# A change to a kernel

A Trainium2 kernel in Tile for eight cores. Each change is traced through the code before it is run; then its result is given, and at the end why.

## The inputs

From the reference program:

~~~python
kernel_name = 'mk_early_fusion_d1_tok_img1024_r4_c20d71'
~~~

The reference program's inputs, by name, type and shape, before any split over the cores:

~~~text
x: bfloat16 [64, 3, 112, 112]
txt: bfloat16 [64, 32, 256]
L0_tok_W1: bfloat16 [768, 256]
L0_tok_b1: bfloat16 [256]
L0_tok_W2: bfloat16 [256, 256]
L0_tok_b2: bfloat16 [256]
L0_attn_w_attn: bfloat16 [768, 256]
L0_attn_w_proj: bfloat16 [256, 256]
L0_ffn_ln1_w: bfloat16 [256]
L0_ffn_ln1_b: bfloat16 [256]
L0_ffn_ln2_w: bfloat16 [256]
L0_ffn_ln2_b: bfloat16 [256]
L0_ffn_attn_gate_w: bfloat16 [256, 8]
L0_ffn_q_w: bfloat16 [8, 256, 128]
L0_ffn_q_b: bfloat16 [8, 128]
L0_ffn_k_w: bfloat16 [256, 128]
L0_ffn_k_b: bfloat16 [128]
L0_ffn_v_w: bfloat16 [256, 128]
L0_ffn_v_b: bfloat16 [128]
L0_ffn_o_w: bfloat16 [8, 128, 256]
L0_ffn_o_b: bfloat16 [8, 256]
L0_ffn_rel_table: bfloat16 [129, 128]
L0_ffn_ff_gate_w: bfloat16 [256, 16]
L0_ffn_ff_w1: bfloat16 [16, 256, 128]
L0_ffn_ff_b1: bfloat16 [16, 128]
L0_ffn_ff_w2: bfloat16 [16, 128, 256]
L0_ffn_ff_b2: bfloat16 [16, 256]
~~~

## The kernel

This version passes the check below.

~~~python
import math
import concourse.bass as bass
import concourse.tile as tile
from concourse import mybir
from concourse.masks import make_identity
BF = mybir.dt.bfloat16
F32 = mybir.dt.float32
AF = mybir.ActivationFunctionType
ALU = mybir.AluOpType
AX = mybir.AxisListType
NI = 8
T = 81
NT = NI * T
D = 256
P = 108
NTILE = NT // P
EPS = 1e-5
SHIFT = 80.0
def input_shard_spec():
    return {
        "x": (("core_a", "core_b", "hbm"), None, None, None),
        "txt": (("core_a", "core_b", "hbm"), None, None),
    }
def kernel(tc: tile.TileContext, ins: dict, outs: list) -> None:
    nc = tc.nc
    out = outs[0]
    W = {k: v for k, v in ins.items()}
    with (
        tc.tile_pool(name="const", bufs=1) as cp,
        tc.tile_pool(name="work", bufs=2) as wp,
        tc.tile_pool(name="ps2", bufs=2, space=bass.MemoryType.PSUM) as pp2,
        tc.tile_pool(name="ps1", bufs=4, space=bass.MemoryType.PSUM) as pp1,
    ):
        ecm = tc.tile_pool(name="early", bufs=1)
        ep = ecm.__enter__()
        def ps_pair(dt=F32):
            return pp2.tile([128, 2, 512], F32, name="pair")
        def ps_one(shape, dt=F32):
            return pp1.tile(shape, dt, name="one")
        xs = ep.tile([56, 3, 16, 112], BF, name="xs")
        xap = ins["x"][:, :, :, :].rearrange("b c (gh py) w -> b gh c (py w)", py=16)
        for c in range(3):
            nc.sync.dma_start(
                out=xs[:, c].rearrange("p a w -> p (a w)"),
                in_=xap[:, :, c, :],
            )
        w1 = ep.tile([128, 6, D], BF, name="w1")
        nc.scalar.dma_start(out=w1[:], in_=W["L0_tok_W1"][:, :].rearrange("(kc p) d -> p kc d", p=128))
        wa = ep.tile([128, 6, D], BF, name="wa")
        nc.scalar.dma_start(out=wa[:], in_=W["L0_attn_w_attn"][:, :].rearrange("(oc p) c -> p oc c", p=128))
        wpn = ep.tile([128, 2, D], BF, name="wpn")
        nc.scalar.dma_start(out=wpn[:], in_=W["L0_attn_w_proj"][:, :].rearrange("(oc p) c -> p oc c", p=128))
        vrow = ep.tile([38, 128], BF, name="vrow")
        nc.vector.memset(vrow[:], 0.0)
        o = 0
        VOFF = {}
        for nm, n in (("L0_tok_b1", 2), ("L0_ffn_ln1_w", 2), ("L0_ffn_ln1_b", 2), ("L0_ffn_ln2_w", 2),
                      ("L0_ffn_ln2_b", 2), ("L0_ffn_q_b", 8), ("L0_ffn_k_b", 1), ("L0_ffn_v_b", 1), ("L0_ffn_ff_b1", 16)):
            a = W[nm]
            src = a[:, :] if len(a.shape) == 2 else a[:].rearrange("(n p) -> n p", p=128)
            nc.gpsimd.dma_start(out=vrow[o:o + n, :], in_=src)
            VOFF[nm] = o
            o += n
        w2 = ep.tile([128, 2, D], BF, name="w2")
        nc.sync.dma_start(out=w2[:], in_=W["L0_tok_W2"][:, :].rearrange("(kc p) d -> p kc d", p=128))
        base = ep.tile([P, NTILE, D], BF, name="base")
        b2 = W["L0_tok_b2"]
        nc.sync.dma_start(
            out=base[:].rearrange("p j d -> p (j d)").rearrange("p (j d) -> p j d", d=D),
            in_=b2[:].rearrange("(o j d) -> o j d", o=1, j=1).to_broadcast([P, NTILE, D]),
        )
        for i in range(NI):
            t0, t1 = i * T + 49, (i + 1) * T
            while t0 < t1:
                j = t0 // P
                te = min(t1, (j + 1) * P)
                s = t0 - (i * T + 49)
                nc.sync.dma_start(out=base[t0 - j * P:te - j * P, j, :], in_=ins["txt"][i, s:s + te - t0, :])
                t0 = te
        qw = cp.tile([128, 8, 2, 128], BF, name="qw")
        for c in range(2):
            nc.sync.dma_start(out=qw[:, :, c, :], in_=W["L0_ffn_q_w"][:, :, :].rearrange("e (c p) h -> c p e h", p=128)[c])
        kw = cp.tile([128, 2, 128], BF, name="kw")
        nc.sync.dma_start(out=kw[:], in_=W["L0_ffn_k_w"][:, :].rearrange("(c p) h -> p c h", p=128))
        vw = cp.tile([128, 2, 128], BF, name="vw")
        nc.sync.dma_start(out=vw[:], in_=W["L0_ffn_v_w"][:, :].rearrange("(c p) h -> p c h", p=128))
        agw = cp.tile([128, 2, 8], BF, name="agw")
        nc.sync.dma_start(out=agw[:], in_=W["L0_ffn_attn_gate_w"][:, :].rearrange("(c p) h -> p c h", p=128))
        fgw = cp.tile([128, 2, 16], BF, name="fgw")
        nc.sync.dma_start(out=fgw[:], in_=W["L0_ffn_ff_gate_w"][:, :].rearrange("(c p) h -> p c h", p=128))
        rt = cp.tile([128, 2, 128], BF, name="rt")
        nc.sync.dma_start(out=rt[:, 0, :], in_=W["L0_ffn_rel_table"][0:128, :])
        nc.sync.dma_start(out=rt[0:1, 1, :], in_=W["L0_ffn_rel_table"][128:129, :])
        ow = cp.tile([128, 8, D], BF, name="ow")
        nc.sync.dma_start(out=ow[:], in_=W["L0_ffn_o_w"][:, :, :].rearrange("e h d -> h e d"))
        ob = cp.tile([8, D], BF, name="ob")
        nc.sync.dma_start(out=ob[:], in_=W["L0_ffn_o_b"][:, :])
        fb2 = cp.tile([16, D], BF, name="fb2")
        nc.sync.dma_start(out=fb2[:], in_=W["L0_ffn_ff_b2"][:, :])
        fw1 = cp.tile([128, 16, 2, 128], BF, name="fw1")
        for c in range(2):
            nc.sync.dma_start(out=fw1[:, :, c, :], in_=W["L0_ffn_ff_w1"][:, :, :].rearrange("e (c p) h -> c p e h", p=128)[c])
        fw2 = cp.tile([128, 16, D], BF, name="fw2")
        nc.sync.dma_start(out=fw2[:], in_=W["L0_ffn_ff_w2"][:, :, :].rearrange("e h d -> h e d"))
        ident = cp.tile([128, 128], BF, name="ident")
        make_identity(nc, ident[:])
        eps_t = cp.tile([128, 1], F32, name="eps_t")
        nc.vector.memset(eps_t[:], EPS)
        shift_t = cp.tile([128, 1], F32, name="shift_t")
        nc.vector.memset(shift_t[:], -SHIFT)
        ones = cp.tile([128, 1], BF, name="ones")
        nc.vector.memset(ones[:], 1.0)
        pm = cp.tile([128, 2], F32, name="pm")
        pmf = ep.tile([128, 2, 4, 32], BF, name="pmf")
        nc.gpsimd.memset(pmf[:], 0.0)
        for par in range(2):
            nc.gpsimd.tensor_copy(
                pmf[:, par, :, par * 16:par * 16 + 16],
                ident[:].rearrange("p (b r) -> p b r", r=32)[:, :, par * 16:par * 16 + 16],
            )
        nc.vector.reduce_sum(pm[:], pmf[:].rearrange("p a b r -> p a (b r)"), axis=AX.X)
        nc.vector.tensor_scalar_mul(pm[:], pm[:], 0.25)
        E = cp.tile([T, 16, T], BF, name="E")
        dk = ep.tile([T, T], F32, name="dk")
        nc.gpsimd.iota(dk[:], pattern=[[-1, T]], base=0, channel_multiplier=1, allow_small_or_imprecise_dtypes=True)
        dkm = ep.tile([T, T], F32, name="dkm")
        nc.gpsimd.tensor_scalar_min(dkm[:], dk[:], 0.0)
        c01 = ep.tile([T, T], BF, name="c01")
        nc.gpsimd.memset(c01[:], 1.0)
        nc.gpsimd.affine_select(out=c01[:], in_=c01[:], pattern=[[1, T]], compare_op=ALU.is_ge, fill=0.0, base=0, channel_multiplier=-1)
        HORD = []
        for r in range(4):
            for m in range(2):
                for par in range(2):
                    HORD.append(8 * m + 2 * r + par)
        for idx, h in enumerate(HORD):
            slope = 2.0 ** (-0.5 * (h + 1))
            nc.scalar.activation(E[:, idx, :], dkm[:], AF.Exp, scale=slope)
        nc.gpsimd.tensor_tensor(E[:], E[:], c01[:].rearrange("k (o q) -> k o q", o=1).to_broadcast([T, 16, T]), ALU.mult)
        sel = cp.tile([16, 16, 128], BF, name="sel")
        nc.gpsimd.tensor_copy(sel[:], ident[:16, :16].rearrange("p (e o) -> p e o", o=1).to_broadcast([16, 16, 128]))
        vT = cp.tile([128, 38], F32, name="vT")
        tp = ps_one([128, 38], BF)
        nc.tensor.transpose(tp[:], vrow[:], ident[:38, :38])
        nc.vector.tensor_copy(vT[:], tp[:])
        def vec(nm, i=0):
            return vT[:, VOFF[nm] + i:VOFF[nm] + i + 1]
        waT = cp.tile([128, 2, 768], BF, name="waT")
        for c in range(2):
            tp = ps_one([128, 768], BF)
            for oc in range(6):
                nc.tensor.transpose(tp[:, oc * 128:(oc + 1) * 128], wa[:, oc, c * 128:(c + 1) * 128], ident[:])
            nc.vector.tensor_copy(waT[:, c, :], tp[:])
        wpT = cp.tile([128, 2, D], BF, name="wpT")
        tp = ps_one([128, 2, D], BF)
        for c in range(2):
            for oc in range(2):
                nc.tensor.transpose(tp[:, c, oc * 128:(oc + 1) * 128], wpn[:, oc, c * 128:(c + 1) * 128], ident[:])
        nc.vector.tensor_copy(wpT[:], tp[:])
        SC = 128.0 ** -0.5
        R = cp.tile([128, 161 + 47], BF, name="R")
        rbe = cp.tile([128, 2], F32, name="rbe")
        tp = ps_one([128, 2, 128], BF)
        nc.tensor.transpose(tp[:, 0, :], rt[:, 0, :], ident[:])
        nc.tensor.transpose(tp[:, 1, 0:1], rt[0:1, 1, :], ident[0:1, 0:1])
        nc.vector.tensor_scalar_mul(rbe[:, 0:1], tp[:, 0, 0:1], SC)
        nc.vector.tensor_scalar_mul(rbe[:, 1:2], tp[:, 1, 0:1], SC)
        nc.vector.tensor_scalar_mul(R[:, 16:144], tp[:, 0, :], SC)
        nc.vector.tensor_copy(R[:, 0:16], rbe[:, 0:1].to_broadcast([128, 16]))
        nc.vector.tensor_copy(R[:, 144:208], rbe[:, 1:2].to_broadcast([128, 64]))
        vbd = ep.tile([128, 8, 8], BF, name="vbd")
        nc.vector.memset(vbd[:], 0.0)
        nc.vector.tensor_copy(vbd[:].rearrange("p a b -> p (a b)")[:, 0:64:9], vec("L0_ffn_v_b").to_broadcast([128, 8]))
        b1d = ep.tile([128, 16, 16], BF, name="b1d")
        nc.vector.memset(b1d[:], 0.0)
        o1 = VOFF["L0_ffn_ff_b1"]
        nc.vector.tensor_copy(b1d[:].rearrange("p a b -> p (a b)")[:, 0:256:17], vT[:, o1:o1 + 16])
        nb1 = cp.tile([128, 16], F32, name="nb1")
        nc.vector.tensor_scalar_mul(nb1[:], vT[:, o1:o1 + 16], -1.0)
        Cm = cp.tile([8, D], BF, name="Cm")
        C2 = cp.tile([16, D], BF, name="C2")
        def build_consts():
            ps = ps_one([8, D])
            for e in range(8):
                nc.tensor.matmul(ps[:], vbd[:, e, :], ow[:, e, :], start=(e == 0), stop=(e == 7))
            nc.vector.tensor_tensor(Cm[:], ps[:], ob[:], ALU.add)
            ps = ps_one([16, D])
            for e in range(16):
                nc.tensor.matmul(ps[:], b1d[:, e, :], fw2[:, e, :], start=(e == 0), stop=(e == 15))
            nc.vector.tensor_tensor(C2[:], ps[:], fb2[:], ALU.add)
        pT = ep.tile([128, 6, 392], BF, name="pT")
        xr = ep.tile([56, 3, 7, 16, 16], BF, name="xr")
        for c in range(3):
            nc.vector.tensor_copy(xr[:, c], xs[:, c].rearrange("p py (gw px) -> p gw py px", gw=7))
            tp = ps_one([128, 2, 392], BF)
            for hf in range(2):
                for gw in range(7):
                    nc.tensor.transpose(
                        tp[:, hf, gw * 56:(gw + 1) * 56],
                        xr[:, c, gw, hf * 8:(hf + 1) * 8, :].rearrange("p a b -> p (a b)"),
                        ident[:56, :56],
                    )
            if c == 1:
                nc.scalar.copy(pT[:, 2 * c:2 * c + 2, :], tp[:])
            else:
                nc.vector.tensor_copy(pT[:, 2 * c:2 * c + 2, :], tp[:])
        sT = ep.tile([128, 2, NI, T], BF, name="sT")
        nc.gpsimd.memset(sT[:], 0.0)
        for dh in range(2):
            ps = ps_one([128, 392])
            for kc in range(6):
                nc.tensor.matmul(ps[:], w1[:, kc, dh * 128:(dh + 1) * 128], pT[:, kc, :], start=(kc == 0), stop=(kc == 5))
            for b in range(0, NI, 4):
                nc.scalar.activation(
                    sT[:, dh, b:b + 4, 0:49].rearrange("p b (gh gw) -> p b gh gw", gw=7),
                    ps[:].rearrange("p (gw b gh) -> p b gh gw", gw=7, b=8)[:, b:b + 4],
                    AF.Silu, bias=vec("L0_tok_b1", dh),
                )
        sTf = sT[:].rearrange("p c b t -> p c (b t)")
        h = cp.tile([P, NTILE, D], F32, name="h")
        xT = cp.tile([128, 2, NT], BF, name="xT")
        Qm = cp.tile([128, 2, 2, NT], BF, name="Qm")
        kT = cp.tile([128, 2, NT], BF, name="kT")
        Vx = cp.tile([T, NI, 16, 17], BF, name="Vx")
        nc.gpsimd.memset(Vx[:, :, :, 16:17], 1.0)
        yT = cp.tile([128, 2, NT], BF, name="yT")
        src = cp.tile([P, NTILE, D], F32, name="src")
        x1T = cp.tile([128, 2, NT], BF, name="x1T")
        qT = cp.tile([128, 8, NT], BF, name="qT")
        k2T = cp.tile([128, NT + 47], BF, name="k2T")
        nc.gpsimd.memset(k2T[:, NT:], 0.0)
        V2 = cp.tile([T, NI, 128], BF, name="V2")
        ctT = cp.tile([128, 8, NT], BF, name="ctT")
        gT = cp.tile([8, NT], BF, name="gT")
        x2 = cp.tile([P, NTILE, D], F32, name="x2")
        hx = cp.tile([P, NTILE, D], F32, name="hx")
        x2T = cp.tile([128, 2, NT], BF, name="x2T")
        g2T = cp.tile([16, NT], BF, name="g2T")
        fin = cp.tile([P, NTILE, D], BF, name="fin")
        def stats(srct, ha, nm):
            mv = wp.tile([P, 3, 2], F32, name="mv" + nm)
            for jj in range(3):
                st = wp.tile([P, 6], F32, name="st" + nm)
                nc.vector.bn_stats(st[:], srct[:, ha * 3 + jj, :])
                nc.vector.bn_aggr(mv[:, jj, :], st[:])
            return mv
        def rsqrt(dst, var, nm):
            ln = wp.tile([P, 3], F32, name="ln" + nm)
            nc.scalar.activation(ln[:], var, AF.Ln, bias=eps_t[:P, :])
            nc.scalar.activation(dst, ln[:], AF.Exp, scale=-0.5)
        def to_T(srct, ha, mv, rs, dstT, w=None, b=None, nm=""):
            tp = ps_one([128, 2, 324], BF)
            for jj in range(3):
                xb = wp.tile([P, D], BF, name="xb")
                nc.vector.tensor_scalar(xb[:], srct[:, ha * 3 + jj, :], mv[:, jj, 0:1], rs[:, jj:jj + 1], ALU.subtract, ALU.mult)
                for c in range(2):
                    nc.tensor.transpose(tp[:, c, jj * P:(jj + 1) * P], xb[:, c * 128:(c + 1) * 128], ident[:P, :P])
            sl = slice(ha * 324, (ha + 1) * 324)
            if w is None:
                nc.vector.tensor_copy(dstT[:, :, sl], tp[:])
            else:
                nc.vector.tensor_scalar(dstT[:, 0, sl], tp[:, 0, :], vec(w, 0), vec(b, 0), ALU.mult, ALU.add)
                nc.scalar.activation(dstT[:, 1, sl], tp[:, 1, :], AF.Identity, bias=vec(b, 1), scale=vec(w, 1))
        def tok_out(ha):
            for jj in range(3):
                j = ha * 3 + jj
                ps = ps_one([P, D])
                for c in range(2):
                    nc.tensor.matmul(ps[:], sTf[:, c, j * P:(j + 1) * P], w2[:, c, :], start=(c == 0), stop=(c == 1))
                nc.vector.tensor_tensor(h[:, j, :], ps[:], base[:, j, :], ALU.add)
        def attn_qkv(ha):
            mv = stats(h, ha, "a")
            rs = wp.tile([P, 3], F32, name="rsa")
            rsqrt(rs[:], mv[:, :, 1], "a")
            to_T(h, ha, mv, rs, xT)
            sl = slice(ha * 324, (ha + 1) * 324)
            for m in range(2):
                ps = ps_one([128, 324])
                for c in range(2):
                    nc.tensor.matmul(ps[:], waT[:, c, m * 128:(m + 1) * 128], xT[:, c, sl], start=(c == 0), stop=(c == 1))
                nc.scalar.activation(Qm[:, m, 0, sl], ps[:], AF.Copy, scale=pm[:, 0:1])
                nc.vector.tensor_scalar_mul(Qm[:, m, 1, sl], ps[:], pm[:, 1:2])
                ps = ps_one([128, 324])
                for c in range(2):
                    nc.tensor.matmul(ps[:], waT[:, c, 256 + m * 128:256 + (m + 1) * 128], xT[:, c, sl], start=(c == 0), stop=(c == 1))
                nc.vector.tensor_copy(kT[:, m, sl], ps[:])
            for i2 in range(2):
                ps = ps_one([128, 2, D])
                i0 = ha * 4 + i2 * 2
                for ii in range(2):
                    for c in range(2):
                        nc.tensor.matmul(ps[:T, ii, :], xT[:, c, (i0 + ii) * T:(i0 + ii + 1) * T], waT[:, c, 512:768], start=(c == 0), stop=(c == 1))
                nc.scalar.copy(Vx[:, i0:i0 + 2, :, 0:16], ps[:T].rearrange("p i (hh d) -> p i hh d", d=16))
        def attn_core(ha):
            tp = ps_one([128, 2, 4, 82], BF)
            for ii in range(4):
                i = ha * 4 + ii
                s0 = i * T
                PT = wp.tile([T, 16 * T + 47], BF, name="PT", bufs=3)
                nc.gpsimd.memset(PT[:, 16 * T:], 0.0)
                for rp in range(2):
                    S = ps_pair()
                    for r2 in range(2):
                        r = rp * 2 + r2
                        for m in range(2):
                            nc.tensor.matmul(
                                S[:T, r2, m * 162:(m + 1) * 162],
                                kT[32 * r:32 * r + 32, m, s0:s0 + T],
                                Qm[32 * r:32 * r + 32, m, :, s0:s0 + T],
                                start=True, stop=True,
                            )
                    nc.scalar.activation(
                        PT[:, rp * 648:(rp + 1) * 648].rearrange("p (a b) -> p a b", a=2),
                        S[:T, :, 0:324], AF.Exp)
                nc.vector.tensor_tensor(PT[:, 0:1296], PT[:, 0:1296], E[:].rearrange("p a q -> p (a q)"), ALU.mult)
                yps = ps_one([128, 16, 17])
                for idx, hd in enumerate(HORD):
                    nc.tensor.matmul(yps[:, hd, :], PT[:, idx * T:idx * T + 128], Vx[:, i, hd, :], start=True, stop=True)
                rc = wp.tile([T, 16], F32, name="rc")
                nc.vector.reciprocal(rc[:], yps[:T, :, 16])
                yb = wp.tile([T, 16, 16], BF, name="yb")
                nc.vector.tensor_tensor(yb[:], yps[:T, :, 0:16], rc[:].rearrange("p (a o) -> p a o", o=1).to_broadcast([T, 16, 16]), ALU.mult)
                ybf = yb[:].rearrange("p a b -> p (a b)")
                for c in range(2):
                    nc.tensor.transpose(tp[:, c, ii, 0:T], ybf[:, c * 128:(c + 1) * 128], ident[:T, :T])
            sl = slice(ha * 324, (ha + 1) * 324)
            nc.scalar.copy(yT[:, :, sl].rearrange("p c (i t) -> p c i t", t=T), tp[:, :, :, 0:T])
            for jj in range(3):
                j = ha * 3 + jj
                ps = ps_one([P, D])
                for c in range(2):
                    nc.tensor.matmul(ps[:], yT[:, c, j * P:(j + 1) * P], wpT[:, c, :], start=(c == 0), stop=(c == 1))
                nc.vector.tensor_tensor(h[:, j, :], ps[:], h[:, j, :], ALU.add)
        def topk_gates(lg, n, a, E_, G, nm):
            l = wp.tile([n, a, E_], F32, name="l" + nm)
            nc.vector.tensor_copy(l[:], lg)
            m8 = wp.tile([n, a, 8], F32, name="m8" + nm)
            for k in range(a):
                nc.vector.max(out=m8[:, k, :], in_=l[:, k, :])
            d = wp.tile([n, a, E_], F32, name="d" + nm)
            nc.vector.tensor_tensor(d[:], l[:], m8[:, :, 0:1].to_broadcast([n, a, E_]), ALU.subtract)
            nc.scalar.activation(d[:], d[:], AF.Exp)
            mk = wp.tile([n, a, E_], F32, name="mk" + nm)
            nc.vector.tensor_tensor(mk[:], l[:], m8[:, :, 1:2].to_broadcast([n, a, E_]), ALU.is_ge)
            nc.vector.tensor_tensor(mk[:], mk[:], d[:], ALU.mult)
            s = wp.tile([n, a], F32, name="s" + nm)
            nc.vector.reduce_sum(s[:], mk[:], axis=AX.X)
            nc.vector.reciprocal(s[:], s[:])
            nc.vector.tensor_tensor(G, mk[:], s[:].rearrange("p (a o) -> p a o", o=1).to_broadcast([n, a, E_]), ALU.mult)
        def moa_qkv(ha):
            mv = stats(h, ha, "b")
            r1 = wp.tile([P, 3], F32, name="r1")
            rsqrt(r1[:], mv[:, :, 1], "b1")
            v2 = wp.tile([P, 3], F32, name="v2")
            nc.vector.tensor_tensor(v2[:], r1[:], r1[:], ALU.mult)
            nc.vector.tensor_tensor(v2[:], v2[:], mv[:, :, 1], ALU.mult)
            r2 = wp.tile([P, 3], F32, name="r2")
            rsqrt(r2[:], v2[:], "b2")
            nc.vector.tensor_tensor(r2[:], r2[:], r1[:], ALU.mult)
            to_T(h, ha, mv, r2, x1T, "L0_ffn_ln1_w", "L0_ffn_ln1_b")
            for jj in range(3):
                j = ha * 3 + jj
                nc.gpsimd.tensor_scalar(src[:, j, :], h[:, j, :], mv[:, jj, 0:1], r1[:, jj:jj + 1], ALU.subtract, ALU.mult)
            sl = slice(ha * 324, (ha + 1) * 324)
            lg = ps_one([128, 4, 8])
            for ii in range(4):
                i = ha * 4 + ii
                for c in range(2):
                    nc.tensor.matmul(lg[:T, ii, :], x1T[:, c, i * T:(i + 1) * T], agw[:, c, :], start=(c == 0), stop=(c == 1))
            G = wp.tile([T, 4, 8], F32, name="G")
            topk_gates(lg[:T], T, 4, 8, G[:], "g1")
            Gb = wp.tile([T, 4, 8], BF, name="Gb")
            nc.vector.tensor_copy(Gb[:], G[:])
            ps = ps_one([128, 324])
            for c in range(2):
                nc.tensor.matmul(ps[:], kw[:, c, :], x1T[:, c, sl], start=(c == 0), stop=(c == 1))
            km = wp.tile([128, 4], F32, name="km")
            nc.vector.reduce_sum(km[:], ps[:].rearrange("p (i t) -> p i t", t=T), axis=AX.X)
            nc.vector.tensor_scalar_mul(km[:], km[:], -1.0 / T)
            for ii in range(4):
                nc.vector.tensor_scalar(k2T[:, (ha * 4 + ii) * T:(ha * 4 + ii + 1) * T], ps[:, ii * T:(ii + 1) * T],
                                        km[:, ii:ii + 1], SC, ALU.add, ALU.mult)
            ps = ps_one([128, 4, 128])
            for ii in range(4):
                i = ha * 4 + ii
                for c in range(2):
                    nc.tensor.matmul(ps[:T, ii, :], x1T[:, c, i * T:(i + 1) * T], vw[:, c, :], start=(c == 0), stop=(c == 1))
            nc.scalar.copy(V2[:, ha * 4:ha * 4 + 4, :], ps[:T])
            for e in range(8):
                ps = ps_one([128, 324])
                for c in range(2):
                    nc.tensor.matmul(ps[:], qw[:, e, c, :], x1T[:, c, sl], start=(c == 0), stop=(c == 1))
                if e % 2 == 0:
                    nc.scalar.activation(qT[:, e, sl], ps[:], AF.Identity, bias=vec("L0_ffn_q_b", e))
                else:
                    nc.vector.tensor_scalar_add(qT[:, e, sl], ps[:], vec("L0_ffn_q_b", e))
            gtp = ps_one([8, 4, 82], BF)
            for ii in range(4):
                nc.tensor.transpose(gtp[:, ii, 0:T], Gb[:, ii, :], ident[:T, :T])
            nc.vector.tensor_copy(gT[:, sl].rearrange("p (i t) -> p i t", t=T), gtp[:, :, 0:T])
            return G
        QB = [(0, 14), (14, 14), (28, 14), (42, 13), (55, 13), (68, 13)]
        def moa_core(ha, G):
            PT2 = wp.tile([T, 32 * T + 47], BF, name="PT2")
            nc.gpsimd.memset(PT2[:, 32 * T:], 0.0)
            qv = qT[:].rearrange("p e (i t) -> p e i t", t=T)
            for q0, nb in QB:
                S = ps_one([128, 512])
                Sv = S[:, 0:32 * nb].rearrange("p (i e q) -> p i e q", i=4, e=8)
                for ii in range(4):
                    i = ha * 4 + ii
                    nc.tensor.matmul(Sv[:, ii], k2T[:, i * T:i * T + 128], qv[:, :, i, q0:q0 + nb],
                                     start=(ii == 0), stop=False, skip_group_check=True)
                for q in range(nb):
                    st = 80 - (q0 + q)
                    nc.tensor.matmul(Sv[:, :, :, q], R[:, st:st + 128],
                                     qv[:, :, ha * 4:ha * 4 + 4, q0 + q].rearrange("p e i -> p i e"),
                                     start=False, stop=(q == nb - 1), skip_group_check=True)
                nc.scalar.activation(
                    PT2[:, 0:32 * T].rearrange("p (g q) -> p g q", q=T)[:, :, q0:q0 + nb],
                    S[:T, 0:32 * nb].rearrange("p (g q) -> p g q", q=nb), AF.Exp, bias=shift_t[:T, :])
            sm = ps_one([128, 32])
            for j in range(32):
                nc.tensor.matmul(sm[:, j:j + 1], PT2[:, j * T:j * T + 128], ones[:T, :], start=True, stop=True)
            f = wp.tile([T, 32], F32, name="f")
            nc.vector.reciprocal(f[:], sm[:T, :])
            fbf = wp.tile([T, 32], BF, name="fbf")
            nc.vector.tensor_tensor(fbf[:], f[:], G[:].rearrange("p a e -> p (a e)"), ALU.mult)
            for ii in range(4):
                i = ha * 4 + ii
                fb = ps_pair()
                cx = ps_pair()
                fbs = wp.tile([128, 2, 324], BF, name="fbs")
                for e in range(8):
                    nc.tensor.matmul(fb[:, e // 4, (e % 4) * T:(e % 4 + 1) * T], fbf[:, ii * 8 + e:ii * 8 + e + 1].to_broadcast([T, 128]),
                                     ident[:T, :T], start=True, stop=True)
                for g in range(2):
                    nc.tensor.matmul(cx[:, g, 0:324], V2[:, i, :], PT2[:, (ii * 8 + g * 4) * T:(ii * 8 + g * 4 + 4) * T], start=True, stop=True)
                nc.scalar.copy(fbs[:], fb[:, :, 0:324])
                nc.vector.tensor_tensor(
                    ctT[:, :, i * T:(i + 1) * T].rearrange("p (a e) q -> p a e q", a=2),
                    cx[:, :, 0:324].rearrange("p a (e q) -> p a e q", e=4), fbs[:].rearrange("p a (e q) -> p a e q", e=4), ALU.mult)
            for jj in range(3):
                j = ha * 3 + jj
                ps = ps_one([P, D])
                tsl = slice(j * P, (j + 1) * P)
                nc.tensor.matmul(ps[:], gT[:, tsl], Cm[:], start=True, stop=False)
                for e in range(8):
                    nc.tensor.matmul(ps[:], ctT[:, e, tsl], ow[:, e, :], start=False, stop=(e == 7))
                nc.vector.tensor_tensor(x2[:, j, :], ps[:], src[:, j, :], ALU.add)
                nc.gpsimd.tensor_tensor(hx[:, j, :], x2[:, j, :], h[:, j, :], ALU.add)
        def moe(ha):
            mv = stats(x2, ha, "c")
            rs = wp.tile([P, 3], F32, name="rsc")
            rsqrt(rs[:], mv[:, :, 1], "c")
            to_T(x2, ha, mv, rs, x2T, "L0_ffn_ln2_w", "L0_ffn_ln2_b")
            sl = slice(ha * 324, (ha + 1) * 324)
            lg = ps_one([P, 3, 16])
            for jj in range(3):
                j = ha * 3 + jj
                for c in range(2):
                    nc.tensor.matmul(lg[:, jj, :], x2T[:, c, j * P:(j + 1) * P], fgw[:, c, :], start=(c == 0), stop=(c == 1))
            G2 = wp.tile([P, 3, 16], BF, name="G2")
            topk_gates(lg[:], P, 3, 16, G2[:], "g2")
            gtp = ps_one([16, 324], BF)
            for jj in range(3):
                nc.tensor.transpose(gtp[:, jj * P:(jj + 1) * P], G2[:, jj, :], ident[:P, :P])
            nc.vector.tensor_copy(g2T[:, sl], gtp[:])
            acc = [ps_pair(), ps_pair()]
            def av(jj):
                return acc[jj // 2][:P, jj % 2, 0:D]
            for jj in range(3):
                nc.tensor.matmul(av(jj), g2T[:, ha * 324 + jj * P:ha * 324 + (jj + 1) * P], C2[:], start=True, stop=False)
            for e in range(16):
                gb = ps_one([128, 324])
                nc.tensor.matmul(gb[:], sel[:, e, :], g2T[:, sl], start=True, stop=True)
                gbs = wp.tile([128, 324], BF, name="gbs")
                nc.scalar.copy(gbs[:], gb[:])
                ps = ps_one([128, 324])
                for c in range(2):
                    nc.tensor.matmul(ps[:], fw1[:, e, c, :], x2T[:, c, sl], start=(c == 0), stop=(c == 1))
                hT = wp.tile([128, 324], BF, name="hT", bufs=3)
                nc.vector.scalar_tensor_tensor(hT[:], ps[:], nb1[:, e:e + 1], gbs[:], ALU.max, ALU.mult)
                for jj in range(3):
                    nc.tensor.matmul(av(jj), hT[:, jj * P:(jj + 1) * P], fw2[:, e, :], start=False, stop=(e == 15))
            for jj in range(3):
                j = ha * 3 + jj
                nc.vector.tensor_tensor(fin[:, j, :], av(jj), hx[:, j, :], ALU.add)
        for ha in range(2):
            tok_out(ha)
        for ha in range(2):
            attn_qkv(ha)
        build_consts()
        ecm.__exit__(None, None, None)
        lcm = tc.tile_pool(name="late", bufs=1, reuse_waits="tile")
        lp = lcm.__enter__()
        every = lp.tile([P, 8, NTILE, D], BF, name="every")
        for ha in range(2):
            attn_core(ha)
        Gs = [moa_qkv(ha) for ha in range(2)]
        for ha in range(2):
            moa_core(ha, Gs[ha])
        for ha in range(2):
            moe(ha)
        with tc.collective(replica_groups=[list(range(8))], shared_outs=[every[:]], sems=1) as cc:
            (recv,) = cc.sems
            cc.remote_dma_broadcast_einops(
                every[:].rearrange("p r a f -> p r (a f)"), fin[:].rearrange("p a f -> p (a f)"),
                remote_sem=recv, repeat="R p f -> S p R f")
            cc.wait_inc(recv, 16, acquire=[every[:]])
        ov = out[:, :, :].rearrange("b t d -> (b t) d").rearrange("(r j p) d -> p r j d", r=8, p=P)
        nc.sync.dma_start(out=ov, in_=every[:])
        lcm.__exit__(None, None, None)
~~~

## The check

Each version is built for the chip and then run in the instruction-level simulator with its race detector on. The run must end, and the outputs must be finite and agree with the reference within bounds. A version can fail by a data race, a semaphore race, a deadlock, NaN or inf, wrong values, a read of memory that it has not written, or a refusal by the build. The simulator fills memory that was never written with NaN and refuses most reads of bytes that still belong to an earlier tile. Tile gives a tile its slot at its first write; tiles of one tag take their slots in the order in which the code first writes them, while other ready work may be reordered; a deadlock over slots is found when the kernel is built.

## Change 1, to the kernel above

~~~diff
--- before.py
+++ after.py
@@ -16,6 +16,8 @@
 NTILE = NT // P
 EPS = 1e-5
 SHIFT = 80.0
+ACT_E = (1, 3, 5, 7, 9, 11, 13, 15)
+GRP = (((0, 3),), ((0, 2), (2, 1)))
 def input_shard_spec():
     return {
         "x": (("core_a", "core_b", "hbm"), None, None, None),
@@ -37,73 +39,60 @@
             return pp2.tile([128, 2, 512], F32, name="pair")
         def ps_one(shape, dt=F32):
             return pp1.tile(shape, dt, name="one")
+        ident = cp.tile([128, 128], BF, name="ident")
+        make_identity(nc, ident[:])
         xs = ep.tile([56, 3, 16, 112], BF, name="xs")
         xap = ins["x"][:, :, :, :].rearrange("b c (gh py) w -> b gh c (py w)", py=16)
         for c in range(3):
-            nc.sync.dma_start(
-                out=xs[:, c].rearrange("p a w -> p (a w)"),
-                in_=xap[:, :, c, :],
-            )
+            nc.sync.dma_start(out=xs[:, c].rearrange("p a w -> p (a w)"), in_=xap[:, :, c, :])
         w1 = ep.tile([128, 6, D], BF, name="w1")
         nc.scalar.dma_start(out=w1[:], in_=W["L0_tok_W1"][:, :].rearrange("(kc p) d -> p kc d", p=128))
-        wa = ep.tile([128, 6, D], BF, name="wa")
-        nc.scalar.dma_start(out=wa[:], in_=W["L0_attn_w_attn"][:, :].rearrange("(oc p) c -> p oc c", p=128))
-        wpn = ep.tile([128, 2, D], BF, name="wpn")
-        nc.scalar.dma_start(out=wpn[:], in_=W["L0_attn_w_proj"][:, :].rearrange("(oc p) c -> p oc c", p=128))
-        vrow = ep.tile([38, 128], BF, name="vrow")
-        nc.vector.memset(vrow[:], 0.0)
+        vrow = ep.tile([36, 128], BF, name="vrow")
         o = 0
         VOFF = {}
         for nm, n in (("L0_tok_b1", 2), ("L0_ffn_ln1_w", 2), ("L0_ffn_ln1_b", 2), ("L0_ffn_ln2_w", 2),
                       ("L0_ffn_ln2_b", 2), ("L0_ffn_q_b", 8), ("L0_ffn_k_b", 1), ("L0_ffn_v_b", 1), ("L0_ffn_ff_b1", 16)):
+            VOFF[nm] = (o, n)
+            o += n
+        def load_vec(eng, nm):
+            o, n = VOFF[nm]
             a = W[nm]
-            src = a[:, :] if len(a.shape) == 2 else a[:].rearrange("(n p) -> n p", p=128)
-            nc.gpsimd.dma_start(out=vrow[o:o + n, :], in_=src)
-            VOFF[nm] = o
-            o += n
+            eng.dma_start(out=vrow[o:o + n, :], in_=a[:, :] if len(a.shape) == 2 else a[:].rearrange("(n p) -> n p", p=128))
         w2 = ep.tile([128, 2, D], BF, name="w2")
-        nc.sync.dma_start(out=w2[:], in_=W["L0_tok_W2"][:, :].rearrange("(kc p) d -> p kc d", p=128))
-        base = ep.tile([P, NTILE, D], BF, name="base")
-        b2 = W["L0_tok_b2"]
-        nc.sync.dma_start(
-            out=base[:].rearrange("p j d -> p (j d)").rearrange("p (j d) -> p j d", d=D),
-            in_=b2[:].rearrange("(o j d) -> o j d", o=1, j=1).to_broadcast([P, NTILE, D]),
-        )
-        for i in range(NI):
-            t0, t1 = i * T + 49, (i + 1) * T
-            while t0 < t1:
-                j = t0 // P
-                te = min(t1, (j + 1) * P)
-                s = t0 - (i * T + 49)
-                nc.sync.dma_start(out=base[t0 - j * P:te - j * P, j, :], in_=ins["txt"][i, s:s + te - t0, :])
-                t0 = te
+        nc.scalar.dma_start(out=w2[:], in_=W["L0_tok_W2"][:, :].rearrange("(kc p) d -> p kc d", p=128))
+        txt = ep.tile([128, 2, D], BF, name="txt")
+        nc.sync.dma_start(out=txt[:], in_=ins["txt"][:, :, :].rearrange("(a b) t d -> (b t) a d", a=2))
+        b2 = ep.tile([1, D], BF, name="b2")
+        nc.scalar.dma_start(out=b2[:], in_=W["L0_tok_b2"][:].rearrange("(o d) -> o d", o=1))
+        wa = ep.tile([128, 6, D], BF, name="wa")
+        nc.sync.dma_start(out=wa[:], in_=W["L0_attn_w_attn"][:, :].rearrange("(oc p) c -> p oc c", p=128))
+        wpn = ep.tile([128, 2, D], BF, name="wpn")
+        nc.sync.dma_start(out=wpn[:], in_=W["L0_attn_w_proj"][:, :].rearrange("(oc p) c -> p oc c", p=128))
+        for nm in VOFF:
+            load_vec(nc.scalar if nm in ("L0_tok_b1", "L0_ffn_q_b", "L0_ffn_ff_b1") else nc.gpsimd, nm)
+        rt = ep.tile([128, 2, 128], BF, name="rt")
+        nc.scalar.dma_start(out=rt[:, 0, :], in_=W["L0_ffn_rel_table"][0:128, :])
+        nc.scalar.dma_start(out=rt[0:1, 1, :], in_=W["L0_ffn_rel_table"][128:129, :])
         qw = cp.tile([128, 8, 2, 128], BF, name="qw")
-        for c in range(2):
-            nc.sync.dma_start(out=qw[:, :, c, :], in_=W["L0_ffn_q_w"][:, :, :].rearrange("e (c p) h -> c p e h", p=128)[c])
+        nc.sync.dma_start(out=qw[:].rearrange("p e c h -> p (e c) h"), in_=W["L0_ffn_q_w"][:, :, :].rearrange("e (c p) h -> p (e c) h", p=128))
         kw = cp.tile([128, 2, 128], BF, name="kw")
-        nc.sync.dma_start(out=kw[:], in_=W["L0_ffn_k_w"][:, :].rearrange("(c p) h -> p c h", p=128))
+        nc.scalar.dma_start(out=kw[:], in_=W["L0_ffn_k_w"][:, :].rearrange("(c p) h -> p c h", p=128))
         vw = cp.tile([128, 2, 128], BF, name="vw")
-        nc.sync.dma_start(out=vw[:], in_=W["L0_ffn_v_w"][:, :].rearrange("(c p) h -> p c h", p=128))
+        nc.scalar.dma_start(out=vw[:], in_=W["L0_ffn_v_w"][:, :].rearrange("(c p) h -> p c h", p=128))
         agw = cp.tile([128, 2, 8], BF, name="agw")
         nc.sync.dma_start(out=agw[:], in_=W["L0_ffn_attn_gate_w"][:, :].rearrange("(c p) h -> p c h", p=128))
         fgw = cp.tile([128, 2, 16], BF, name="fgw")
         nc.sync.dma_start(out=fgw[:], in_=W["L0_ffn_ff_gate_w"][:, :].rearrange("(c p) h -> p c h", p=128))
-        rt = cp.tile([128, 2, 128], BF, name="rt")
-        nc.sync.dma_start(out=rt[:, 0, :], in_=W["L0_ffn_rel_table"][0:128, :])
-        nc.sync.dma_start(out=rt[0:1, 1, :], in_=W["L0_ffn_rel_table"][128:129, :])
         ow = cp.tile([128, 8, D], BF, name="ow")
         nc.sync.dma_start(out=ow[:], in_=W["L0_ffn_o_w"][:, :, :].rearrange("e h d -> h e d"))
         ob = cp.tile([8, D], BF, name="ob")
         nc.sync.dma_start(out=ob[:], in_=W["L0_ffn_o_b"][:, :])
         fb2 = cp.tile([16, D], BF, name="fb2")
         nc.sync.dma_start(out=fb2[:], in_=W["L0_ffn_ff_b2"][:, :])
-        fw1 = cp.tile([128, 16, 2, 128], BF, name="fw1")
-        for c in range(2):
-            nc.sync.dma_start(out=fw1[:, :, c, :], in_=W["L0_ffn_ff_w1"][:, :, :].rearrange("e (c p) h -> c p e h", p=128)[c])
         fw2 = cp.tile([128, 16, D], BF, name="fw2")
         nc.sync.dma_start(out=fw2[:], in_=W["L0_ffn_ff_w2"][:, :, :].rearrange("e h d -> h e d"))
-        ident = cp.tile([128, 128], BF, name="ident")
-        make_identity(nc, ident[:])
+        fw1 = cp.tile([128, 16, 2, 128], BF, name="fw1")
+        nc.sync.dma_start(out=fw1[:].rearrange("p e c h -> p (e c) h"), in_=W["L0_ffn_ff_w1"][:, :, :].rearrange("e (c p) h -> p (e c) h", p=128))
         eps_t = cp.tile([128, 1], F32, name="eps_t")
         nc.vector.memset(eps_t[:], EPS)
         shift_t = cp.tile([128, 1], F32, name="shift_t")
@@ -111,15 +100,18 @@
         ones = cp.tile([128, 1], BF, name="ones")
         nc.vector.memset(ones[:], 1.0)
         pm = cp.tile([128, 2], F32, name="pm")
-        pmf = ep.tile([128, 2, 4, 32], BF, name="pmf")
-        nc.gpsimd.memset(pmf[:], 0.0)
-        for par in range(2):
-            nc.gpsimd.tensor_copy(
-                pmf[:, par, :, par * 16:par * 16 + 16],
-                ident[:].rearrange("p (b r) -> p b r", r=32)[:, :, par * 16:par * 16 + 16],
-            )
-        nc.vector.reduce_sum(pm[:], pmf[:].rearrange("p a b r -> p a (b r)"), axis=AX.X)
+        nc.vector.reduce_sum(
+            pm[:].rearrange("p (a o) -> p a o", o=1),
+            ident[:].rearrange("p (b a r) -> p a b r", a=2, r=16), axis=AX.XY)
+        Sel = ep.tile([128, 4 * T], BF, name="Sel")
+        nc.vector.memset(Sel[:], 0.0)
+        for i in range(4):
+            nc.vector.tensor_copy(Sel[32 * i:32 * i + 32, i * T + 49:(i + 1) * T], ident[32 * i:32 * i + 32, 32 * i:32 * i + 32])
+        imask = ep.tile([1, 4, T], BF, name="imask")
+        nc.vector.memset(imask[:], 1.0)
+        nc.vector.memset(imask[:, :, 49:], 0.0)
         nc.vector.tensor_scalar_mul(pm[:], pm[:], 0.25)
+        nc.scalar.preload_act_table_set("natural_log_exp_and_others")
         E = cp.tile([T, 16, T], BF, name="E")
         dk = ep.tile([T, T], F32, name="dk")
         nc.gpsimd.iota(dk[:], pattern=[[-1, T]], base=0, channel_multiplier=1, allow_small_or_imprecise_dtypes=True)
@@ -137,14 +129,46 @@
             slope = 2.0 ** (-0.5 * (h + 1))
             nc.scalar.activation(E[:, idx, :], dkm[:], AF.Exp, scale=slope)
         nc.gpsimd.tensor_tensor(E[:], E[:], c01[:].rearrange("k (o q) -> k o q", o=1).to_broadcast([T, 16, T]), ALU.mult)
-        sel = cp.tile([16, 16, 128], BF, name="sel")
-        nc.gpsimd.tensor_copy(sel[:], ident[:16, :16].rearrange("p (e o) -> p e o", o=1).to_broadcast([16, 16, 128]))
-        vT = cp.tile([128, 38], F32, name="vT")
-        tp = ps_one([128, 38], BF)
-        nc.tensor.transpose(tp[:], vrow[:], ident[:38, :38])
+        pT = ep.tile([128, 6, 392], BF, name="pT")
+        xr = ep.tile([56, 3, 7, 16, 16], BF, name="xr")
+        for c in range(3):
+            xv = xs[:, c].rearrange("p py (gw px) -> p gw py px", gw=7)
+            if c == 1:
+                nc.scalar.copy(xr[:, c], xv)
+            else:
+                nc.vector.tensor_copy(xr[:, c], xv)
+            tp = ps_one([128, 2, 392], BF)
+            for hf in range(2):
+                for gw in range(7):
+                    nc.tensor.transpose(
+                        tp[:, hf, gw * 56:(gw + 1) * 56],
+                        xr[:, c, gw, hf * 8:(hf + 1) * 8, :].rearrange("p a b -> p (a b)"),
+                        ident[:56, :56],
+                    )
+            if c == 1:
+                nc.scalar.copy(pT[:, 2 * c:2 * c + 2, :], tp[:])
+            else:
+                nc.vector.tensor_copy(pT[:, 2 * c:2 * c + 2, :], tp[:])
+        vT = cp.tile([128, 36], F32, name="vT")
+        tp = ps_one([128, 36], BF)
+        nc.tensor.transpose(tp[:], vrow[:], ident[:36, :36])
         nc.vector.tensor_copy(vT[:], tp[:])
         def vec(nm, i=0):
-            return vT[:, VOFF[nm] + i:VOFF[nm] + i + 1]
+            return vT[:, VOFF[nm][0] + i:VOFF[nm][0] + i + 1]
+        sT = ep.tile([128, 2, NI, T], BF, name="sT")
+        nc.gpsimd.memset(sT[:, :, :, 49:], 0.0)
+        nc.scalar.preload_act_table_set("silu_and_others")
+        for dh in range(2):
+            ps = ps_one([128, 392])
+            for kc in range(6):
+                nc.tensor.matmul(ps[:], w1[:, kc, dh * 128:(dh + 1) * 128], pT[:, kc, :], start=(kc == 0), stop=(kc == 5))
+            for b in range(0, NI, 4):
+                nc.scalar.activation(
+                    sT[:, dh, b:b + 4, 0:49].rearrange("p b (gh gw) -> p b gh gw", gw=7),
+                    ps[:].rearrange("p (gw b gh) -> p b gh gw", gw=7, b=8)[:, b:b + 4],
+                    AF.Silu, bias=vec("L0_tok_b1", dh),
+                )
+        nc.scalar.preload_act_table_set("natural_log_exp_and_others")
         waT = cp.tile([128, 2, 768], BF, name="waT")
         for c in range(2):
             tp = ps_one([128, 768], BF)
@@ -173,8 +197,10 @@
         nc.vector.tensor_copy(vbd[:].rearrange("p a b -> p (a b)")[:, 0:64:9], vec("L0_ffn_v_b").to_broadcast([128, 8]))
         b1d = ep.tile([128, 16, 16], BF, name="b1d")
         nc.vector.memset(b1d[:], 0.0)
-        o1 = VOFF["L0_ffn_ff_b1"]
-        nc.vector.tensor_copy(b1d[:].rearrange("p a b -> p (a b)")[:, 0:256:17], vT[:, o1:o1 + 16])
+        o1 = VOFF["L0_ffn_ff_b1"][0]
+        for e in range(16):
+            if e not in ACT_E:
+                nc.vector.tensor_copy(b1d[:, e, e:e + 1], vT[:, o1 + e:o1 + e + 1])
         nb1 = cp.tile([128, 16], F32, name="nb1")
         nc.vector.tensor_scalar_mul(nb1[:], vT[:, o1:o1 + 16], -1.0)
         Cm = cp.tile([8, D], BF, name="Cm")
@@ -188,34 +214,6 @@
             for e in range(16):
                 nc.tensor.matmul(ps[:], b1d[:, e, :], fw2[:, e, :], start=(e == 0), stop=(e == 15))
             nc.vector.tensor_tensor(C2[:], ps[:], fb2[:], ALU.add)
-        pT = ep.tile([128, 6, 392], BF, name="pT")
-        xr = ep.tile([56, 3, 7, 16, 16], BF, name="xr")
-        for c in range(3):
-            nc.vector.tensor_copy(xr[:, c], xs[:, c].rearrange("p py (gw px) -> p gw py px", gw=7))
-            tp = ps_one([128, 2, 392], BF)
-            for hf in range(2):
-                for gw in range(7):
-                    nc.tensor.transpose(
-                        tp[:, hf, gw * 56:(gw + 1) * 56],
-                        xr[:, c, gw, hf * 8:(hf + 1) * 8, :].rearrange("p a b -> p (a b)"),
-                        ident[:56, :56],
-                    )
-            if c == 1:
-                nc.scalar.copy(pT[:, 2 * c:2 * c + 2, :], tp[:])
-            else:
-                nc.vector.tensor_copy(pT[:, 2 * c:2 * c + 2, :], tp[:])
-        sT = ep.tile([128, 2, NI, T], BF, name="sT")
-        nc.gpsimd.memset(sT[:], 0.0)
-        for dh in range(2):
-            ps = ps_one([128, 392])
-            for kc in range(6):
-                nc.tensor.matmul(ps[:], w1[:, kc, dh * 128:(dh + 1) * 128], pT[:, kc, :], start=(kc == 0), stop=(kc == 5))
-            for b in range(0, NI, 4):
-                nc.scalar.activation(
-                    sT[:, dh, b:b + 4, 0:49].rearrange("p b (gh gw) -> p b gh gw", gw=7),
-                    ps[:].rearrange("p (gw b gh) -> p b gh gw", gw=7, b=8)[:, b:b + 4],
-                    AF.Silu, bias=vec("L0_tok_b1", dh),
-                )
         sTf = sT[:].rearrange("p c b t -> p c (b t)")
         h = cp.tile([P, NTILE, D], F32, name="h")
         xT = cp.tile([128, 2, NT], BF, name="xT")
@@ -227,8 +225,8 @@
         src = cp.tile([P, NTILE, D], F32, name="src")
         x1T = cp.tile([128, 2, NT], BF, name="x1T")
         qT = cp.tile([128, 8, NT], BF, name="qT")
-        k2T = cp.tile([128, NT + 47], BF, name="k2T")
-        nc.gpsimd.memset(k2T[:, NT:], 0.0)
+        k2T = cp.tile([128, 2, 372], BF, name="k2T")
+        nc.gpsimd.memset(k2T[:, :, 324:], 0.0)
         V2 = cp.tile([T, NI, 128], BF, name="V2")
         ctT = cp.tile([128, 8, NT], BF, name="ctT")
         gT = cp.tile([8, NT], BF, name="gT")
@@ -265,9 +263,12 @@
             for jj in range(3):
                 j = ha * 3 + jj
                 ps = ps_one([P, D])
-                for c in range(2):
-                    nc.tensor.matmul(ps[:], sTf[:, c, j * P:(j + 1) * P], w2[:, c, :], start=(c == 0), stop=(c == 1))
-                nc.vector.tensor_tensor(h[:, j, :], ps[:], base[:, j, :], ALU.add)
+                tl = slice(jj * P, (jj + 1) * P)
+                nc.tensor.matmul(ps[:], Sel[:, tl], txt[:, ha, :], start=True, stop=False)
+                nc.tensor.matmul(ps[:], imask[:].rearrange("o i t -> o (i t)")[:, tl], b2[:], start=False, stop=False)
+                for c in range(2):
+                    nc.tensor.matmul(ps[:], sTf[:, c, j * P:(j + 1) * P], w2[:, c, :], start=False, stop=(c == 1))
+                nc.scalar.copy(h[:, j, :], ps[:])
         def attn_qkv(ha):
             mv = stats(h, ha, "a")
             rs = wp.tile([P, 3], F32, name="rsa")
@@ -378,7 +379,7 @@
             nc.vector.reduce_sum(km[:], ps[:].rearrange("p (i t) -> p i t", t=T), axis=AX.X)
             nc.vector.tensor_scalar_mul(km[:], km[:], -1.0 / T)
             for ii in range(4):
-                nc.vector.tensor_scalar(k2T[:, (ha * 4 + ii) * T:(ha * 4 + ii + 1) * T], ps[:, ii * T:(ii + 1) * T],
+                nc.vector.tensor_scalar(k2T[:, ha, ii * T:(ii + 1) * T], ps[:, ii * T:(ii + 1) * T],
                                         km[:, ii:ii + 1], SC, ALU.add, ALU.mult)
             ps = ps_one([128, 4, 128])
             for ii in range(4):
@@ -409,7 +410,7 @@
                 Sv = S[:, 0:32 * nb].rearrange("p (i e q) -> p i e q", i=4, e=8)
                 for ii in range(4):
                     i = ha * 4 + ii
-                    nc.tensor.matmul(Sv[:, ii], k2T[:, i * T:i * T + 128], qv[:, :, i, q0:q0 + nb],
+                    nc.tensor.matmul(Sv[:, ii], k2T[:, ha, ii * T:ii * T + 128], qv[:, :, i, q0:q0 + nb],
                                      start=(ii == 0), stop=False, skip_group_check=True)
                 for q in range(nb):
                     st = 80 - (q0 + q)
@@ -426,20 +427,20 @@
             nc.vector.reciprocal(f[:], sm[:T, :])
             fbf = wp.tile([T, 32], BF, name="fbf")
             nc.vector.tensor_tensor(fbf[:], f[:], G[:].rearrange("p a e -> p (a e)"), ALU.mult)
+            row = wp.tile([1, 16 * 324], BF, name="row", bufs=1)
+            frow = row[:, 0:32 * T]
+            nc.sync.dma_start(out=frow, in_=fbf[:])
+            fbc = wp.tile([128, T, 4, 8], BF, name="fbc", bufs=1)
+            nc.gpsimd.partition_broadcast(fbc[:].rearrange("p t a e -> p (t a e)"), frow, channels=128)
             for ii in range(4):
                 i = ha * 4 + ii
-                fb = ps_pair()
                 cx = ps_pair()
-                fbs = wp.tile([128, 2, 324], BF, name="fbs")
-                for e in range(8):
-                    nc.tensor.matmul(fb[:, e // 4, (e % 4) * T:(e % 4 + 1) * T], fbf[:, ii * 8 + e:ii * 8 + e + 1].to_broadcast([T, 128]),
-                                     ident[:T, :T], start=True, stop=True)
                 for g in range(2):
                     nc.tensor.matmul(cx[:, g, 0:324], V2[:, i, :], PT2[:, (ii * 8 + g * 4) * T:(ii * 8 + g * 4 + 4) * T], start=True, stop=True)
-                nc.scalar.copy(fbs[:], fb[:, :, 0:324])
                 nc.vector.tensor_tensor(
                     ctT[:, :, i * T:(i + 1) * T].rearrange("p (a e) q -> p a e q", a=2),
-                    cx[:, :, 0:324].rearrange("p a (e q) -> p a e q", e=4), fbs[:].rearrange("p a (e q) -> p a e q", e=4), ALU.mult)
+                    cx[:, :, 0:324].rearrange("p a (e q) -> p a e q", e=4),
+                    fbc[:, :, ii, :].rearrange("p q (a e) -> p a e q", a=2), ALU.mult)
             for jj in range(3):
                 j = ha * 3 + jj
                 ps = ps_one([P, D])
@@ -466,26 +467,48 @@
             for jj in range(3):
                 nc.tensor.transpose(gtp[:, jj * P:(jj + 1) * P], G2[:, jj, :], ident[:P, :P])
             nc.vector.tensor_copy(g2T[:, sl], gtp[:])
-            acc = [ps_pair(), ps_pair()]
-            def av(jj):
-                return acc[jj // 2][:P, jj % 2, 0:D]
-            for jj in range(3):
-                nc.tensor.matmul(av(jj), g2T[:, ha * 324 + jj * P:ha * 324 + (jj + 1) * P], C2[:], start=True, stop=False)
-            for e in range(16):
-                gb = ps_one([128, 324])
-                nc.tensor.matmul(gb[:], sel[:, e, :], g2T[:, sl], start=True, stop=True)
-                gbs = wp.tile([128, 324], BF, name="gbs")
-                nc.scalar.copy(gbs[:], gb[:])
-                ps = ps_one([128, 324])
-                for c in range(2):
-                    nc.tensor.matmul(ps[:], fw1[:, e, c, :], x2T[:, c, sl], start=(c == 0), stop=(c == 1))
-                hT = wp.tile([128, 324], BF, name="hT", bufs=3)
-                nc.vector.scalar_tensor_tensor(hT[:], ps[:], nb1[:, e:e + 1], gbs[:], ALU.max, ALU.mult)
-                for jj in range(3):
-                    nc.tensor.matmul(av(jj), hT[:, jj * P:(jj + 1) * P], fw2[:, e, :], start=False, stop=(e == 15))
-            for jj in range(3):
-                j = ha * 3 + jj
-                nc.vector.tensor_tensor(fin[:, j, :], av(jj), hx[:, j, :], ALU.add)
+            grow = wp.tile([1, 16 * 324], BF, name="row", bufs=1)
+            nc.sync.dma_start(out=grow[:], in_=g2T[:, sl])
+            gbc = wp.tile([128, 16, 324], BF, name="gbc", bufs=1)
+            nc.gpsimd.partition_broadcast(gbc[:].rearrange("p e t -> p (e t)"), grow[:], channels=128)
+            for t0, nt in GRP[ha]:
+                acc = ps_pair()
+                def av(jj):
+                    return acc[:P, jj // 2, (jj % 2) * D:(jj % 2 + 1) * D]
+                h0, s0 = t0 * P, ha * 324 + t0 * P
+                n = nt * P
+                for jj in range(nt):
+                    nc.tensor.matmul(av(jj), g2T[:, s0 + jj * P:s0 + (jj + 1) * P], C2[:], start=(jj % 2 == 0), stop=False,
+                                     skip_group_check=True)
+                for e in range(16):
+                    ps = ps_one([128, 324])
+                    for c in range(2):
+                        nc.tensor.matmul(ps[:, 0:n], fw1[:, e, c, :], x2T[:, c, s0:s0 + n], start=(c == 0), stop=(c == 1))
+                    hT = wp.tile([128, 324], BF, name="hT", bufs=3)
+                    if e in ACT_E:
+                        hr = wp.tile([128, 324], BF, name="hr", bufs=3)
+                        nc.scalar.activation(hr[:, 0:n], ps[:, 0:n], AF.Relu, bias=vec("L0_ffn_ff_b1", e))
+                        nc.gpsimd.tensor_tensor(hT[:, 0:n], hr[:, 0:n], gbc[:, e, h0:h0 + n], ALU.mult)
+                    else:
+                        nc.vector.scalar_tensor_tensor(hT[:, 0:n], ps[:, 0:n], nb1[:, e:e + 1], gbc[:, e, h0:h0 + n], ALU.max, ALU.mult)
+                    for jj in range(nt):
+                        nc.tensor.matmul(av(jj), hT[:, jj * P:(jj + 1) * P], fw2[:, e, :], start=False, stop=(e == 15),
+                                         skip_group_check=True)
+                for jj in range(nt):
+                    j = ha * 3 + t0 + jj
+                    nc.vector.tensor_tensor(fin[:, j, :], av(jj), hx[:, j, :], ALU.add)
+                send(ha * 3 + t0, nt)
+        def send(j0, nj):
+            et = lp.tile([P, 8, nj, D], BF, name="every%d" % j0)
+            with tc.collective(replica_groups=[list(range(8))], shared_outs=[et[:]], sems=1) as cc:
+                (recv,) = cc.sems
+                cc.remote_dma_broadcast_einops(
+                    et[:].rearrange("p r a f -> p r (a f)"), fin[:, j0:j0 + nj, :].rearrange("p a f -> p (a f)"),
+                    remote_sem=recv, repeat="R p f -> S p R f")
+                cc.wait_inc(recv, 16, acquire=[et[:]])
+            ov = out[:, :, :].rearrange("b t d -> (b t) d").rearrange("(r j p) d -> p r j d", r=8, p=P)
+            for jj in range(nj):
+                nc.sync.dma_start(out=ov[:, :, j0 + jj, :], in_=et[:, :, jj, :])
         for ha in range(2):
             tok_out(ha)
         for ha in range(2):
@@ -494,20 +517,13 @@
         ecm.__exit__(None, None, None)
         lcm = tc.tile_pool(name="late", bufs=1, reuse_waits="tile")
         lp = lcm.__enter__()
-        every = lp.tile([P, 8, NTILE, D], BF, name="every")
-        for ha in range(2):
-            attn_core(ha)
-        Gs = [moa_qkv(ha) for ha in range(2)]
-        for ha in range(2):
-            moa_core(ha, Gs[ha])
-        for ha in range(2):
-            moe(ha)
-        with tc.collective(replica_groups=[list(range(8))], shared_outs=[every[:]], sems=1) as cc:
-            (recv,) = cc.sems
-            cc.remote_dma_broadcast_einops(
-                every[:].rearrange("p r a f -> p r (a f)"), fin[:].rearrange("p a f -> p (a f)"),
-                remote_sem=recv, repeat="R p f -> S p R f")
-            cc.wait_inc(recv, 16, acquire=[every[:]])
-        ov = out[:, :, :].rearrange("b t d -> (b t) d").rearrange("(r j p) d -> p r j d", r=8, p=P)
-        nc.sync.dma_start(out=ov, in_=every[:])
+        attn_core(0)
+        Gs = [None, None]
+        Gs[0] = moa_qkv(0)
+        attn_core(1)
+        moa_core(0, Gs[0])
+        Gs[1] = moa_qkv(1)
+        moe(0)
+        moa_core(1, Gs[1])
+        moe(1)
         lcm.__exit__(None, None, None)
~~~

### Trace

1. Hunks in diff order.
- `ACT_E` and `GRP` are added.
- `ident` moves to the front.
- `vrow` shrinks from 38 to 36 rows and loses its memset. `VOFF` holds pairs.
- `base` goes; `txt`, `b2`, `Sel` and `imask` come in. `rt` moves to the early pool.
- The `qw` and `fw1` loads are merged, and DMA queues change.
- `pm` is reduced directly from `ident`.
- Activation table preloads are added. `sel` goes, and the patch and silu block moves up.
- `b1d` is filled only for experts outside `ACT_E`.
- `k2T` becomes [128,2,372].
- `tok_out` accumulates four matmuls.
- `moa_core` and `moe` replace matmul broadcasts with a DMA to `row` and a `partition_broadcast`.
- `moe` packs its accumulators into one pair per group.
- Three `send` collectives replace one, and the stages are reordered.

2. `vrow`: does any row stay unwritten? Counts 2+2+2+2+2+8+1+1+16 = 36. `for nm in VOFF` loads every name, and the transpose reads 36 rows with `ident[:36, :36]`. Every row has a writer.

3. Token inputs. `txt` maps (b t) to 4×32 = 128 partitions and a to the half. `Sel` puts a one at row 32i+t, column 81i+49+t; for i=3 the columns are 292..323, 32 wide. Thus `Sel[:, tl]` against `txt[:, ha, :]` places image 4ha+i's text. `imask` adds b2 only at columns 0..48 of each image. `sT[:, :, :, 49:]` is zero, so text tokens get no patch term. That reproduces `base`: text in place of b2 at text tokens. Flags run start=True, False, False, stop at c==1, all on one output range, so the first clears the written bits and the rest add. The K=1 matmul has both operands at partition 0. Values agree.

4. `pm`: "p (b a r)" with a=2, r=16 gives b=4. Summing b and r yields 1 where p%32 falls in half a, exactly what `pmf` gave; the 0.25 follows. The output view [128,2,1] keeps one value per (p,a).

5. Merged weights: in "e (c p) h", the e step is 2·128·128 elements and the c step 128·128, so (e c) merges with one step. The destination's e and c merge as well. Element (e,c,h) lands where the loop put it.

6. `k2T`: writes cover 0:324 per half, and the memset covers 324:372. The largest read is 243+128 = 371. Half 0 no longer reads into half 1, which matters because `moa_core(0, Gs[0])` now precedes `moa_qkv(1)`. Every byte read is written earlier. In the same reordered stretch, `qv` is read at images 4ha..4ha+3 only, so half 0's core needs nothing from half 1.

7. `row` in `moa_core`: the DMA copies `fbf` [81,32] into `frow` [1,2592]. Element counts match, in t-major order. Is the differing shape accepted by the builder? The printed lines do not decide it; the Trainium skill does not say. `fbc` is [128,T,4,8], so `fbc[:, :, ii, :]` rearranged to "p a e q" gives gate (ii, e) at token q, matching `cx`. Only the written 2592 elements of `row` are broadcast.

8. `grow`: `g2T[:, sl]` is [16,324], flattened to 5184 as e-major, and `gbc` is [e,t]. It uses the name "row" with bufs=1. Write order is core(0), moe(0), core(1), moe(1); each use ends at its broadcast, which depends on nothing later. No cycle over that slot. `gbc` and `fbc` likewise have one user at a time.

9. Pool neighbours: `nc.gpsimd.tensor_tensor(hT..., hr..., gbc...)` follows a Pool broadcast. Can it read stale bytes? The GPSIMD page in the Trainium skill warns that consecutive Pool instructions do not form a barrier between cores. Here `gbc` is a tracked tile with a read-after-write dependency, and Tile generates the semaphores. All three operands are in SBUF, as that engine requires.

10. Expert arithmetic. For e in `ACT_E`: relu(ps+b1)·g, no constant needed, and `b1d` stays zero there. Otherwise: max(ps,−b1)·g plus b1·g through `C2`. Both equal relu(ps+b1)·g. `hT` and `hr` are written in 0:n and read in the first nt·108 columns: n=324, then 216, then 108.

11. Accumulators. For nt=3, av(0) and av(1) share bank 0 at columns 0..255 and 256..511, and av(2) sits in bank 1. Start flags are True, False, True. The PSUM page of the Trainium skill says the start clears bits for the whole bank over the written quadrants. So av(1)'s first matmul finds clear bits and overwrites, provided av(0) comes first. It is first in code, with the same operands ready, and same-bank accesses inside one tile are kept in queue order. No later start hits the bank: expert matmuls use start=False. For (0,2) the second start never occurs; (2,1) uses av(0) on a fresh pair. Closed.

12. PSUM slots: pair 2×2 banks plus one 4 banks = 8. `acc` holds one pair through the expert loop while `ps` cycles through ones; nothing in that loop asks for another pair.

13. SBUF bytes per partition, padded to 32.
- const: 112544.
- work: small tiles 6656, PT 8064, PT2 10560, row 10368, fbc 5184, gbc 10368, hT and hr 4032, total 55232.
- early: xs 10752, w1 3072, vrow 256, w2 1024, txt 1024, b2 512, wa 3072, wpn 1024, rt 512, Sel and imask 1344, dk, dkm and c01 896, pT 4704, xr 10752, sT 2592, vbd 128, b1d 512, total 42176.
- Sum: 209952 against about 208 KiB. It fits by about 2,900 bytes.
- late: 12288+8192+4096 = 24576, below early.

14. `send`: `every0`, `every3` and `every5` are separate tiles, so no receive buffer is reused. `fin[:, j0:j0+nj]` is written just before each send. `wait_inc(recv, 16, acquire=[et[:]])` precedes the output DMAs. Output slices j0..j0+nj−1 cover 0..5 once each. Could sync's wait on one receive block a peer? Each send needs only its own core's earlier work, and all cores share one order, so no cycle. Could two collectives meet on one semaphore? Each has its own context; whether the number is recycled is in the builder, not printed.

15. `preload_act_table_set("silu_and_others")`: the set name is not in the printed lines, so its existence is open. Results do not depend on the preload, since the ScalarE page says the compiler back end places a load before every activation that needs one. `rt` and the other early tiles are last read before `ecm.__exit__`, `build_consts()` included.

16. Weighing: no fault was found. What remains open is builder acceptance (reshaping DMA, broadcast operand, set name), tight space, and semaphores of back-to-back collectives. The riskiest new access is av(1) starting without a clear; it is closed by `start=(jj % 2 == 0)` on av(0) of the same bank issued first. The forecast is a pass.

Verdict before the run: it passes the check (chance of passing: 71 in 100).

### Result

The version passed the check.

## Why change 1 passed

A near version produced NaN or inf:

~~~text
concourse.bass_interp.WorkerFailure: Worker process crashed during simulation: 1 (exit code 1), 2 (exit code 1), 3 (exit code 1), 4 (exit code 1), 5 (exit code 1), 6 (exit code 1), 7 (exit code 1), 8 (exit code 1)
Worker 1 raised bass_rust.NonfiniteError: one_261 has 256 nan elements, 5.263157894736842%
(The other workers' errors are in this exception's `raised`, and on stderr.)
~~~

From that version to this one (the hunks that bear on the fault; 4 others are left out):

~~~diff
--- before.py
+++ after.py
@@ -48,5 +48,5 @@
         w1 = ep.tile([128, 6, D], BF, name="w1")
         nc.scalar.dma_start(out=w1[:], in_=W["L0_tok_W1"][:, :].rearrange("(kc p) d -> p kc d", p=128))
-        vrow = ep.tile([38, 128], BF, name="vrow")
+        vrow = ep.tile([36, 128], BF, name="vrow")
         o = 0
         VOFF = {}
@@ -150,7 +150,7 @@
             else:
                 nc.vector.tensor_copy(pT[:, 2 * c:2 * c + 2, :], tp[:])
-        vT = cp.tile([128, 38], F32, name="vT")
-        tp = ps_one([128, 38], BF)
-        nc.tensor.transpose(tp[:], vrow[:], ident[:38, :38])
+        vT = cp.tile([128, 36], F32, name="vT")
+        tp = ps_one([128, 36], BF)
+        nc.tensor.transpose(tp[:], vrow[:], ident[:36, :36])
         nc.vector.tensor_copy(vT[:], tp[:])
         def vec(nm, i=0):
~~~

The place that could most easily have broken is `vrow`. The change drops `nc.vector.memset(vrow[:], 0.0)`, so every row the transpose reads must come from a DMA.

The list in the `for nm, n in` loop gives 2+2+2+2+2+8+1+1+16 = 36 rows, and `for nm in VOFF:` loads each name. `vrow = ep.tile([36, 128], BF, name="vrow")` and `nc.tensor.transpose(tp[:], vrow[:], ident[:36, :36])` therefore touch only written rows.

The near version kept 38 rows without the memset, so rows 36 and 37 held the simulator's NaN fill. Transposed, they become two columns across 128 partitions of the `[128, 38]` PSUM tile. The message fits exactly: 2·128 = 256 NaN elements, and 256 of 128·38 = 4864 is 5.263 %. The tile name `one_261` is from the `ps_one` tag; the match to this tile rests on that count.

In the original kernel the same two spare rows were harmless because the memset wrote them before the loads.

The rule comes from the check's description: memory never written is NaN. What those rows would hold on the chip is not stated in the pages. Each would reach only an unused column of `vT`, since `VOFF` ends at 36, unless something checks for NaN (not run).

The trace in hindsight. The forecast was right. Step 2 decided the case that the near version's message exposes: it counted 36 rows, noted that every name is loaded, and matched the transpose. Step 1 had recorded the lost memset, though step 16 ranked the `av(1)` start flag as riskier. One sentence of step 14 is too strong: "Each send needs only its own core's earlier work". The `row` and `grow` loads that a later send depends on come on `nc.sync` in the code after the stores of `every0`, which wait for the peers' first sends, so a later send can also wait for peers. Those waits reach back to earlier sends and all cores share one order, so the step's conclusion of no cycle stands. The step 13 totals recount to 112544 + 55232 + 42176 = 209952, about 2,900 below about 212,800.

The pass settles step 7's doubt about the reshaping DMA, step 15's about the set name, step 14's about recycled semaphores, and step 13's space, as far as the build and simulator go. Steps 7, 14 and 15 left these to the builder, outside the printed lines.

To carry over. When a change removes a memset over a staging tile that a transpose reads whole, add up the rows the loads write and compare the sum with the tile's row count and the transpose's extent.
